# A change to a kernel

A Trainium2 kernel in Tile for eight cores. Each change is traced through the code before it is run; then its result is given, and at the end why.

## The inputs

From the reference program:

~~~python
kernel_name = 'mk_seq_postln_d1_jaxref_r4_80f470'
~~~

The reference program's inputs, by name, type and shape, before any split over the cores:

~~~text
L0_attn_x: bfloat16 [1, 4096, 256]
L0_attn_Wq: bfloat16 [256, 256]
L0_attn_Aq: bfloat16 [256, 8]
L0_attn_Bq: bfloat16 [8, 256]
L0_attn_Wk: bfloat16 [256, 256]
L0_attn_Ak: bfloat16 [256, 8]
L0_attn_Bk: bfloat16 [8, 256]
L0_attn_Wv: bfloat16 [256, 256]
L0_attn_Av: bfloat16 [256, 8]
L0_attn_Bv: bfloat16 [8, 256]
L0_attn_Wp: bfloat16 [256, 256]
L0_ffn_Wg: bfloat16 [256, 8]
L0_ffn_W1: bfloat16 [8, 256, 1024]
L0_ffn_b1: bfloat16 [8, 1024]
L0_ffn_W2: bfloat16 [8, 1024, 256]
L0_ffn_b2: bfloat16 [8, 256]
~~~

## The kernel

This version passes the check below. Lines that stand in the diff are not repeated here, as marked.

~~~python
import numpy as np
import ml_dtypes
import concourse.bass as bass
import concourse.tile as tile
from concourse import mybir
F32 = mybir.dt.float32
BF16 = mybir.dt.bfloat16
U32 = mybir.dt.uint32
ALU = mybir.AluOpType
ACT = mybir.ActivationFunctionType
AX = mybir.AxisListType
ENG = mybir.EngineType
GROUP = [list(range(8))]
T, D, H, E, HID = 4096, 256, 16, 8, 1024
CAP = 1076.0
SLOPES = [2.0 ** (-0.5 * (i + 1)) for i in range(H)]
WIN = [min(32, int(np.ceil(87.4 / s / 128.0))) for s in SLOPES]
def input_shard_spec():
# ... lines 19 to 32 stand in the diff
            budget -= self.pull(it)
    def pull(self, it):
        try:
            r = next(it[0])
        except StopIteration:
            self.items.remove(it)
            return 0
        if r < 0:
            it[1] = self.now - r
            return 0
        return r
    def drain(self, it):
        while it in self.items:
            self.pull(it)
    def drain_all(self):
        while self.items:
            self.drain(self.items[0])
def kernel(tc, ins, outs):
    nc = tc.nc
    bf = ml_dtypes.bfloat16
    pid = nc.partition_id()
    x, out = ins["L0_attn_x"], outs[0]
    p = np.arange(128)[:, None]
# ... lines 56 to 68 stand in the diff
    for a in range(4):
# ... lines 70 to 75 stand in the diff
    c_f = nc.inline_tensor(cf_np, name="c_f")
    from contextlib import ExitStack
    with ExitStack() as es:
        sb = lambda name, bufs=1: es.enter_context(tc.sbuf_pool(name=name, bufs=bufs))
        cst = sb("cst")
# ... lines 81 to 107 stand in the diff
                eng.dma_start(out=bnat[:, i, :], in_=ins["L0_attn_B" + "qkv"[i]][:, :])
        def load_piece(m, halves=1):
            xp[m] = xin.tile([128, 8, 256], BF16, name="xp")
# ... lines 111 to 142 stand in the diff
        def load_ffn():
            for e in range(0, 8, 2):
                nc.sync.dma_start(out=w1[:, e:e + 2], in_=ins["L0_ffn_W1"][e:e + 2].rearrange("e (k p) h -> p e k h", p=128))
            for e in range(0, 8, 2):
                nc.sync.dma_start(out=w2[:, e:e + 2], in_=ins["L0_ffn_W2"][e:e + 2].rearrange("e (c p) d -> p e c d", p=128))
        wgf = ctile([128, 2, 8], F32, "wgf")
        eps = ctile([128, 1], F32, "eps")
        nc.vector.memset(eps[:], -0.5)
        econ = ctile([128, 1], F32, "econ")
# ... lines 152 to 171 stand in the diff
                    nc.tensor.matmul(o, lhsT=wnat[n][:, ko, ki * 128:(ki + 1) * 128], rhs=identb, start=True, stop=(n == "p"), skip_group_check=True)
                    if n != "p":
                        nc.tensor.matmul(o, lhsT=bnat[:, i, ki * 128:(ki + 1) * 128], rhs=aT[:, i, ko * 128:(ko + 1) * 128], start=False, stop=True, skip_group_check=True)
            if n in "qk":
                for ki in range(2):
                    nc.vector.tensor_copy(
                        wT[n][:, ki, :].rearrange("p (s g a d) -> p s g a d", s=2, g=2, a=4),
                        ps[:, ki * 256:(ki + 1) * 256].rearrange("p (s a g d) -> p s g a d", s=2, g=2, a=4))
            else:
                nc.vector.tensor_copy(wT[n][:], ps[:].rearrange("p (k o) -> p k o", k=2))
# ... lines 182 to 203 stand in the diff
            xT = big.tile([128, 2, 512], BF16, name="xT%d" % nb)
            yield from tr4(xT, [xp[m][:, nb * 4 + k, :] for k in range(4)])
# ... lines 206 to 219 stand in the diff
                kt = m * 8 + nb * 4 + kk
                for z in range(2):
                    nc.vector.tensor_tensor(
# ... lines 223 to 229 stand in the diff
            groups = []
            nd = [[], []]
            for g in range(2):
                for kt in range(8 * qt):
                    for s in range(2):
                        for a in range(4):
                            if kt < WIN[8 * s + 2 * a + g]:
                                nd[g].append((s, kt, a))
# ... lines 238 to 245 stand in the diff
                        groups.append((r, [[(s, kt, a) for a in a0], [(s, kt, a) for a in a0]]))
            total = sum(len(b) for _, bl in groups for b in bl)
            st = {"started": [False, False], "done": 0, "total": total, "O": None, "qt": qt}
            return [(st, r, bl, i == len(groups) - 1) for i, (r, bl) in enumerate(groups)]
        def do_qk(st, r, bl, last):
            qt = st["qt"]
            for b in bl:
                for (s, kt, a) in b:
# ... lines 254 to 259 stand in the diff
            i = [0, 0]
            while i[0] < len(bl[0]) or i[1] < len(bl[1]):
                for g in range(2):
                    if i[g] >= len(bl[g]):
                        continue
                    s, kt, a = bl[g][i[g]]
                    e = i[g] + 1
# ... lines 267 to 275 stand in the diff
            c0 = 128 - wd
            if r is None:
                P = ppool.tile([128, 2, 4, 128], BF16, name="P")
            else:
                P = pdiag[r]
            lens = [len(b) for b in bl]
            if lens[0] == lens[1]:
                nb = lens[0]
                nc.scalar.activation(out=P[:, :, 0:nb, c0:128], in_=S[:, :, 0:nb * wd].rearrange("p g (n w) -> p g n w", w=wd), func=ACT.Exp, scale=0.25)
            else:
# ... lines 286 to 295 stand in the diff
                for (s, kt, a) in b:
                    f = proj.get(kt // 4)
                    if f is not None and f in fill.items:
                        fill.drain(f)
            if st["O"] is None:
                st["O"] = [pO.tile([128, 512], F32, name="O%d" % u) for u in range(2)]
            for g in range(2):
                for i, (s, kt, a) in enumerate(bl[g]):
# ... lines 304 to 310 stand in the diff
            st = wk.tile([128, 6], F32, name="st")
            nc.vector.bn_stats(out=st[:], in_=src)
            mv = wk.tile([128, 2], F32, name="mv")
            nc.vector.bn_aggr(out=mv[:], in_=st[:])
            rs = wk.tile([128, 1], F32, name="rs")
            nc.vector.tensor_scalar(out=rs[:], in0=mv[:, 1:2], scalar1=1e-5, scalar2=None, op0=ALU.add)
# ... lines 317 to 358 stand in the diff
            i8 = wk.tile([128, 8], U32, name="i8")
            nc.vector.max(out=v8[:], in_=lg[:])
            nc.vector.max_index(out=i8[:], in_max=v8[:], in_values=lg[:])
            i8f = wk.tile([128, 2], F32, name="i8f")
            nc.vector.tensor_copy(i8f[:], i8[:, 0:2])
            oh = wk.tile([128, 2, 8], F32, name="oh")
            for k in range(2):
                nc.vector.tensor_scalar(out=oh[:, k, :], in0=iota8, scalar1=i8f[:, k:k + 1], scalar2=None, op0=ALU.is_equal)
            ohs = wk.tile([128, 8], BF16, name="ohs")
            nc.vector.tensor_tensor(out=ohs[:], in0=oh[:, 0, :], in1=oh[:, 1, :], op=ALU.add)
            allh = wk.tile([128, 8, 8], BF16, name="allh")
            with tc.collective(replica_groups=GROUP, shared_outs=[allh[:]], sems=1) as cc:
# ... lines 371 to 378 stand in the diff
            nc.vector.reciprocal(gt[:, 0:1], gt[:, 0:1])
            nc.vector.tensor_tensor(out=gt[:, 1:2], in0=df[:], in1=gt[:, 0:1], op=ALU.mult)
# ... lines 381 to 442 stand in the diff
                (recv,) = cc.sems
# ... lines 444 to 487 stand in the diff
            S[i] = do_qk(*G[i])
        for i in range(len(G)):
            P = do_exp(S.pop(i), *G[i])
            if i + 2 < len(G):
                S[i + 2] = do_qk(*G[i + 2])
            do_av(P, *G[i])
            if G[i][3]:
                boundary(G[i][0])
            fill.step(400)
        fill.drain_all()
~~~

## The check

Each version is built for the chip and then run in the instruction-level simulator with its race detector on. The run must end, and the outputs must be finite and agree with the reference within bounds. A version can fail by a data race, a semaphore race, a deadlock, NaN or inf, wrong values, a read of memory that it has not written, or a refusal by the build. The simulator fills memory that was never written with NaN and refuses most reads of bytes that still belong to an earlier tile. Tile gives a tile its slot at its first write; tiles of one tag take their slots in the order in which the code first writes them, while other ready work may be reordered; a deadlock over slots is found when the kernel is built.

## Change 1, to the kernel above

~~~diff
--- before.py
+++ after.py
@@ -19,14 +19,15 @@
     return {}
 class Fill:
     def __init__(self):
-        self.items, self.now = [], 0
+        self.items, self.now, self.banks = [], 0, 0
     def add(self, gen):
         it = [gen, 0]
         self.items.append(it)
         return it
     def step(self, budget):
         self.now += 1
-        while budget > 0:
+        self.banks = 0
+        while budget > 0 and self.banks < 2:
             it = next((i for i in self.items if i[1] <= self.now), None)
             if it is None:
                 return
@@ -56,13 +57,14 @@
     t16 = np.arange(16)[None, :]
     mc_np = np.zeros((8, 128, 24), np.float32)
     for c in range(8):
-        mc_np[c, :, :16] = (8 * t16 + c >= p)
+        mc_np[c, :, :16] = -1e5 * (8 * t16 + c < p)
         mc_np[c, :, 16:16 + c] = 1.0
     c_mc = nc.inline_tensor(mc_np.astype(bf), name="c_mc")
     j = (np.arange(32)[None, :] * 128 + np.arange(128)[:, None]).astype(np.float64)
     w_np = np.exp(-j[:, :, None] * np.array(SLOPES)[None, None, :])
     w_np = np.where(w_np < 1.2e-38, 0.0, w_np).astype(np.float32).reshape(128, 512)
-    cb_np = np.zeros((128, 128 + 264), np.float32)
+    cb_np = np.zeros((128, 520), np.float32)
+    cb_np[:, 392:520] = np.arange(128)[None]
     cb_np[:, 0:128] = np.eye(128)
     cb_np[:, 128:256] = (np.arange(128)[:, None] < np.arange(128)[None, :])
     cb_np[:, 256:384] = 1.0
@@ -70,6 +72,8 @@
         cb_np[:, 384 + a] = ((np.arange(128) % 64) // 16 == a)
     c_b = nc.inline_tensor(cb_np.astype(bf), name="c_b")
     c_w = nc.inline_tensor(w_np.astype(bf), name="c_w")
+    sel_np = np.kron(np.eye(8), np.ones((1, 128))).astype(np.float32)
+    c_sel = nc.inline_tensor(sel_np.astype(bf), name="c_sel")
     cf_np = np.zeros((128, 136), np.float32)
     cf_np[:, 0:128] = np.eye(128)
     cf_np[:, 128:136] = np.arange(8)[None]
@@ -81,27 +85,47 @@
         big = sb("big")
         xin = sb("xin", 2)
         wk = sb("wk", 2)
-        ppool = sb("ppool", 4)
+        ppool = sb("ppool", 3)
+        pb = sb("pb", 2)
+        one = sb("one", 1)
         pS = es.enter_context(tc.psum_pool(name="pS", bufs=2))
         pO = es.enter_context(tc.psum_pool(name="pO", bufs=1))
         pM = es.enter_context(tc.psum_pool(name="pM", bufs=2))
         es.enter_context(tc.manual_schedule(engines={ENG.PE, ENG.Activation}))
+        fill = Fill()
+        wide = {"on": False, "half": None, "n": 0}
+        def mm(dt=F32):
+            fill.banks += 1
+            if wide["on"] and dt == F32:
+                wide["n"] += 1
+                if wide["n"] % 3:
+                    if wide["half"] is None:
+                        wide["half"] = pS.tile([128, 2, 512], F32, name="S")
+                        h = wide["half"][:, 0, :]
+                    else:
+                        h = wide["half"][:, 1, :]
+                        wide["half"] = None
+                    return h
+            return pM.tile([128, 512], dt, name="mm")
         def ctile(shape, dt, name):
             return cst.tile(shape, dt, name=name)
-        cb = ctile([128, 392], BF16, "cb")
+        pdiag = [big.tile([128, 2, 4, 128], BF16, name="pd%d" % i) for i in range(8)]
+        cb = ctile([128, 520], BF16, "cb")
         nc.sync.dma_start(out=cb[:], in_=c_b[:, :])
+        iota128 = cb[:, 392:520]
         identb, ustrict, ones_b, bdm = cb[:, 0:128], cb[:, 128:256], cb[:, 256:384], cb[:, 384:388]
         xl = ctile([128, 4, 256], BF16, "xl")
         xq = x[0].rearrange("(q t c) d -> c t q d", t=128, c=8)
         xv = x[0].rearrange("(m k p) d -> m p k d", p=128, k=8)
         xp = [None] * 4
-        wnat = {}
-        for n in "qkvp":
-            wnat[n] = ctile([128, 2, 256], BF16, "wn" + n)
+        hpt = big.tile([128, 4, 8, 256], BF16, name="hp")
+        hp = [hpt[:, i] for i in range(4)]
+        wnat = {n: hpt[:, 0, 2 * i:2 * i + 2, :] for i, n in enumerate("qkvp")}
+        xlT = hpt[:, 1, 0:4, :].rearrange("p (k a) n -> p k (a n)", k=2)
         anat = ctile([128, 2, 3, 8], BF16, "anat")
         bnat = ctile([8, 3, 256], BF16, "bnat")
         def load_w(eng, n):
-            eng.dma_start(out=wnat[n][:], in_=ins["L0_attn_W" + n][:, :].rearrange("(k p) i -> p k i", p=128))
+            eng.dma_start(out=wnat[n], in_=ins["L0_attn_W" + n][:, :].rearrange("(k p) i -> p k i", p=128))
         def load_ab(eng, i):
             with nc.allow_non_contiguous_dma(reason="small lora factors"):
                 eng.dma_start(out=anat[:, :, i, :], in_=ins["L0_attn_A" + "qkv"[i]][:, :].rearrange("(k p) r -> p k r", p=128))
@@ -111,32 +135,41 @@
             n = 8 // halves
             for h in range(halves):
                 nc.sync.dma_start(out=xp[m][:, h * n:(h + 1) * n], in_=xv[m][:, h * n:(h + 1) * n])
+        for i in range(8):
+            nc.gpsimd.memset(pdiag[i][:], 0.0)
+        load_w(nc.sync, "k")
         load_ab(nc.scalar, 1)
-        load_w(nc.scalar, "k")
-        load_ab(nc.gpsimd, 0)
+        load_ab(nc.scalar, 0)
         xp[0] = xin.tile([128, 8, 256], BF16, name="xp")
         nc.sync.dma_start(out=xp[0][:, 0:4], in_=xv[0][:, 0:4])
-        load_w(nc.scalar, "q")
+        load_w(nc.sync, "q")
         nc.sync.dma_start(out=xl[:], in_=xq[bass.ds(pid, 1)].rearrange("o t q d -> (o t) q d"))
-        load_ab(nc.gpsimd, 2)
-        load_w(nc.scalar, "v")
-        wtab = ctile([128, 32, 16], BF16, "wtab")
-        nc.scalar.dma_start(out=wtab[:], in_=c_w[:, :].rearrange("p (k h) -> p k h", h=16))
+        load_ab(nc.scalar, 2)
+        load_w(nc.sync, "v")
+        wtab = ctile([128, 8, 16], BF16, "wtab")
+        nc.scalar.dma_start(out=wtab[:], in_=c_w[:, 0:128].rearrange("p (k h) -> p k h", h=16))
         nc.sync.dma_start(out=xp[0][:, 4:8], in_=xv[0][:, 4:8])
         mc = ctile([128, 24], BF16, "mc")
         nc.gpsimd.dma_start(out=mc[:], in_=c_mc[bass.ds(pid, 1)].rearrange("o p t -> (o p) t"))
         mask, cless = mc[:, 0:16], mc[:, 16:24]
+        xk = ctile([128, 3, 256], BF16, "xk")
+        xo = x[0].rearrange("(m k p) d -> k p m d", p=128, k=8)
+        nc.sync.dma_start(out=xk[:], in_=xo[bass.ds(pid, 1)].rearrange("o p m d -> (o p) m d")[:, 1:4, :])
+        wo = ctile([128, 3, 16], BF16, "wo")
+        with nc.allow_non_contiguous_dma(reason="small"):
+            nc.scalar.dma_start(out=wo[:], in_=c_w[:, :].rearrange("p (m k h) -> k p m h", k=8, h=16)[bass.ds(pid, 1)].rearrange("o p m h -> (o p) m h")[:, 1:4, :])
         load_w(nc.sync, "p")
-        load_piece(1)
         cf = ctile([128, 136], F32, "cf")
         nc.sync.dma_start(out=cf[:], in_=c_f[:, :])
         ident, iota8 = cf[:, 0:128], cf[:, 128:136]
         wg = ctile([128, 2, 8], BF16, "wg")
-        b1n = ctile([64, 128], BF16, "b1n")
+        b1n = ctile([8, 1024], BF16, "b1n")
+        sel = ctile([8, 8, 128], BF16, "sel")
+        nc.sync.dma_start(out=sel[:], in_=c_sel[:, :].rearrange("p (e n) -> p e n", e=8))
         b2n = ctile([8, 256], BF16, "b2n")
         with nc.allow_non_contiguous_dma(reason="small"):
             nc.sync.dma_start(out=wg[:], in_=ins["L0_ffn_Wg"][:, :].rearrange("(k p) e -> p k e", p=128))
-        nc.sync.dma_start(out=b1n[:], in_=ins["L0_ffn_b1"][:, :].rearrange("e (c p) -> (e c) p", p=128))
+        nc.sync.dma_start(out=b1n[:], in_=ins["L0_ffn_b1"][:, :])
         nc.sync.dma_start(out=b2n[:], in_=ins["L0_ffn_b2"][:, :])
         w1 = big.tile([128, 8, 2, 1024], BF16, name="w1")
         w2 = big.tile([128, 8, 8, 256], BF16, name="w2")
@@ -152,20 +185,29 @@
         nc.vector.memset(econ[:], float(np.e))
         warm = ctile([128, 1], F32, "warm")
         nc.scalar.activation(out=warm[:], in_=eps[:], func=ACT.Exp)
-        KT = [big.tile([128, 4096], BF16, name="KT%d" % s) for s in range(2)]
-        V = big.tile([128, 32, 16, 17], BF16, name="V")
+        KT = [big.tile([128, 1024], BF16, name="KT%d" % s) for s in range(2)]
+        V = big.tile([128, 8, 16, 17], BF16, name="V")
+        kvs = big.tile([128, 3, 528], BF16, name="kvs")
+        kva = [big.tile([128, 8, 528], BF16, name="kva%d" % m) for m in range(3)]
+        def K_of(s, g, kt):
+            if kt < 8:
+                return KT[s][64 * g:64 * g + 64, kt * 128:(kt + 1) * 128]
+            return kva[kt // 8 - 1][64 * g:64 * g + 64, kt % 8, s * 128:(s + 1) * 128]
+        def V_of(u, kt, h):
+            if kt < 8:
+                return V[64 * u:64 * u + 64, kt, h, :]
+            return kva[kt // 8 - 1][64 * u:64 * u + 64, kt % 8, 256 + 17 * h:273 + 17 * h]
         Qbd = [big.tile([128, 4, 4, 128], BF16, name="Qbd%d" % s) for s in range(2)]
-        pdiag = [big.tile([128, 2, 4, 128], BF16, name="pd%d" % i) for i in range(8)]
         aT = ctile([8, 3, 256], BF16, "aT")
         wT = {n: ctile([128, 2, 256], BF16, "wT" + n) for n in "qkvp"}
         def prep_a(i):
-            ps = pM.tile([128, 512], F32, name="mm")
+            ps = mm()
             for k in range(2):
                 nc.tensor.matmul(ps[0:8, k * 128:(k + 1) * 128], lhsT=anat[:, k, i, :], rhs=identb, start=True, stop=True)
             nc.vector.tensor_scalar(out=aT[:, i, :], in0=ps[0:8, 0:256], scalar1=2.0, scalar2=None, op0=ALU.mult)
         def prep_w(n):
             i = "qkvp".index(n)
-            ps = pM.tile([128, 512], F32, name="mm")
+            ps = mm()
             for ki in range(2):
                 for ko in range(2):
                     o = ps[:, ki * 256 + ko * 128: ki * 256 + (ko + 1) * 128]
@@ -182,22 +224,19 @@
         def tr4(dst, srcs):
             nn = len(srcs)
             for k in range(2):
-                ps = pM.tile([128, 512], BF16, name="mm")
+                ps = mm(BF16)
                 for n in range(nn):
                     nc.tensor.transpose(ps[:, n * 128:(n + 1) * 128], srcs[n][:, k * 128:(k + 1) * 128], identb)
                 nc.vector.tensor_copy(dst[:, k, 0:nn * 128], ps[:, 0:nn * 128])
                 yield 270
-        def do_q():
-            xlT = big.tile([128, 2, 512], BF16, name="xlT")
-            yield from tr4(xlT, [xl[:, q, :] for q in range(4)])
-            prep_w("q")
+        def q_heads(q0, nq):
             for s in range(2):
-                ps = pM.tile([128, 512], F32, name="mm")
+                ps = mm()
                 for k in range(2):
-                    nc.tensor.matmul(ps[:], lhsT=wT["q"][:, k, s * 128:(s + 1) * 128], rhs=xlT[:, k, :], start=(k == 0), stop=(k == 1))
-                for q in range(4):
+                    nc.tensor.matmul(ps[:, 0:nq * 128], lhsT=wT["q"][:, k, s * 128:(s + 1) * 128], rhs=xlT[:, k, q0 * 128:(q0 + nq) * 128], start=(k == 0), stop=(k == 1))
+                for q in range(nq):
                     nc.vector.tensor_tensor(
-                        out=Qbd[s][:, q], in0=ps[:, q * 128:(q + 1) * 128].unsqueeze(1).to_broadcast([128, 4, 128]),
+                        out=Qbd[s][:, q0 + q], in0=ps[:, q * 128:(q + 1) * 128].unsqueeze(1).to_broadcast([128, 4, 128]),
                         in1=bdm.unsqueeze(2).to_broadcast([128, 4, 128]), op=ALU.mult)
                 yield 530
         def project(m, nb, mid=None):
@@ -206,14 +245,14 @@
             if mid:
                 mid()
             for s in range(2):
-                ps = pM.tile([128, 512], F32, name="mm")
+                ps = mm()
                 for k in range(2):
                     nc.tensor.matmul(ps[:], lhsT=wT["k"][:, k, s * 128:(s + 1) * 128], rhs=xT[:, k, :], start=(k == 0), stop=(k == 1))
                 nc.vector.tensor_copy(KT[s][:, m * 1024 + nb * 512: m * 1024 + (nb + 1) * 512], ps[:])
                 kdone[2 * m + nb] = kdone.get(2 * m + nb, 0) + 1
                 yield 530
             for kk in range(0, 4, 2):
-                ps = pM.tile([128, 512], F32, name="mm")
+                ps = mm()
                 for z in range(2):
                     for k in range(2):
                         nc.tensor.matmul(ps[:, z * 256:(z + 1) * 256], lhsT=xT[:, k, (kk + z) * 128:(kk + z + 1) * 128], rhs=wT["v"][:, k, :], start=(k == 0), stop=(k == 1))
@@ -223,7 +262,27 @@
                         out=V[:, kt + z, :, 0:16], in0=ps[:, z * 256:(z + 1) * 256].rearrange("p (h d) -> p h d", h=16),
                         in1=wtab[:, kt + z, :].unsqueeze(2).to_broadcast([128, 16, 16]), op=ALU.mult)
                 yield 530
-        fill = Fill()
+        def own_tiles():
+            xT = big.tile([128, 2, 512], BF16, name="xT2")
+            yield from tr4(xT, [xk[:, m, :] for m in range(3)])
+            for s in range(2):
+                ps = mm()
+                for k in range(2):
+                    nc.tensor.matmul(ps[:, 0:384], lhsT=wT["k"][:, k, s * 128:(s + 1) * 128], rhs=xT[:, k, 0:384], start=(k == 0), stop=(k == 1))
+                nc.vector.tensor_copy(kvs[:, :, s * 128:(s + 1) * 128], ps[:, 0:384].rearrange("p (m n) -> p m n", m=3))
+                yield 400
+            for m in range(3):
+                ps = mm()
+                for k in range(2):
+                    nc.tensor.matmul(ps[:, 0:256], lhsT=xT[:, k, m * 128:(m + 1) * 128], rhs=wT["v"][:, k, :], start=(k == 0), stop=(k == 1))
+                nc.vector.tensor_tensor(
+                    out=kvs[:, m, 256:528].rearrange("p (h d) -> p h d", d=17)[:, :, 0:16], in0=ps[:, 0:256].rearrange("p (h d) -> p h d", h=16),
+                    in1=wo[:, m, :].unsqueeze(2).to_broadcast([128, 16, 16]), op=ALU.mult)
+                with tc.collective(replica_groups=GROUP, shared_outs=[kva[m][:]], sems=1) as cc:
+                    (recv,) = cc.sems
+                    cc.remote_dma_broadcast_einops(kva[m][:], kvs[:, m, :], remote_sem=recv, repeat="R p f -> S p R f")
+                    cc.wait_inc(recv, 16, acquire=[kva[m][:]])
+                yield 270
         proj = {}
         kdone = {}
         def attention_groups(qt):
@@ -238,8 +297,7 @@
             n = max(len(nd[0]), len(nd[1]))
             for i in range(0, n, 4):
                 groups.append((None, [nd[0][i:i + 4], nd[1][i:i + 4]]))
-            for s in range(2):
-                for r in range(8):
+            for s, r in [(s, 4 * hf + r) for hf in range(2) for s in range(2) for r in range(4)]:
                     kt = 8 * qt + r
                     a0 = [a for a in range(4) if kt < WIN[8 * s + 2 * a + 1]]
                     if a0:
@@ -254,6 +312,9 @@
                     f = proj.get(kt // 4)
                     while f is not None and f in fill.items and kdone.get(kt // 4, 0) < 2:
                         fill.pull(f)
+            if qt:
+                fill.drain(proj["own"])
+                fill.drain(proj["q"])
             S = pS.tile([128, 2, 512], F32, name="S")
             wd = 128 if r is None else 128 - 16 * r
             c0 = 128 - wd
@@ -267,9 +328,14 @@
                     while e < len(bl[g]) and bl[g][e][:2] == (s, kt) and bl[g][e][2] == bl[g][e - 1][2] + 1:
                         e += 1
                     nc.tensor.matmul(S[:, g, i[g] * wd:e * wd].rearrange("p (n w) -> p n w", w=wd),
-                                     lhsT=KT[s][64 * g:64 * g + 64, kt * 128:(kt + 1) * 128],
-                                     rhs=Qbd[s][64 * g:64 * g + 64, qt, a:a + e - i[g], c0:128], start=True, stop=True, skip_group_check=True)
+                                     lhsT=K_of(s, g, kt),
+                                     rhs=Qbd[s][64 * g:64 * g + 64, qt, a:a + e - i[g], c0:128], start=True, stop=(r is None), skip_group_check=True)
                     i[g] = e
+            if r is not None:
+                nb = len(bl[0])
+                for g in range(2):
+                    nc.tensor.matmul(S[:, g, 0:nb * wd].rearrange("p (n w) -> p n w", w=wd)[:, :, 0:16], lhsT=identb,
+                                     rhs=mask.unsqueeze(1).to_broadcast([128, nb, 16]), start=False, stop=True, skip_group_check=True)
             return S
         def do_exp(S, st, r, bl, last):
             wd = 128 if r is None else 128 - 16 * r
@@ -286,10 +352,6 @@
                 for g in range(2):
                     if lens[g]:
                         nc.scalar.activation(out=P[:, g, 0:lens[g], c0:128], in_=S[:, g, 0:lens[g] * wd].rearrange("p (n w) -> p n w", w=wd), func=ACT.Exp, scale=0.25)
-            if r is not None:
-                nb = lens[0]
-                dg = P[:, :, 0:nb, c0:c0 + 16]
-                nc.gpsimd.tensor_tensor(out=dg, in0=dg, in1=mask.unsqueeze(1).unsqueeze(1).to_broadcast([128, 2, nb, 16]), op=ALU.mult)
             return P
         def do_av(P, st, r, bl, last):
             for b in bl:
@@ -304,7 +366,7 @@
                     h = 8 * s + 2 * a + g
                     st["done"] += 1
                     for u in range(2):
-                        nc.tensor.matmul(st["O"][u][:, h * 17:(h + 1) * 17], lhsT=P[64 * u:64 * u + 64, g, i, :], rhs=V[64 * u:64 * u + 64, kt, h, :],
+                        nc.tensor.matmul(st["O"][u][:, h * 17:(h + 1) * 17], lhsT=P[64 * u:64 * u + 64, g, i, :], rhs=V_of(u, kt, h),
                                          start=not st["started"][u], stop=(st["done"] == st["total"]), skip_group_check=True)
                         st["started"][u] = True
         def layernorm(src, dst):
@@ -317,42 +379,62 @@
             nc.gpsimd.tensor_tensor(out=rs[:], in0=rs[:], in1=eps[:], op=ALU.pow)
             nc.vector.tensor_scalar(out=dst, in0=src, scalar1=mv[:, 0:1], scalar2=rs[:], op0=ALU.subtract, op1=ALU.mult)
         srun = ctile([128, 4, 8], BF16, "srun")
-        b1T = ctile([128, 64], F32, "b1T")
-        st_qt = {}
+        bt = {}
+        PE, DV, AC = nc.tensor, nc.vector, nc.scalar
+        pe_n = [PE.shape_register(e) for e in range(8)]
+        dv_n2 = [DV.shape_register(e) for e in range(8)]
+        dv_n4 = [DV.shape_register(8 + e) for e in range(8)]
+        ac_n4 = [AC.shape_register(e) for e in range(8)]
+        ac_n8 = [AC.shape_register(8 + e) for e in range(8)]
+        xg = big.tile([128, 8, 2, 128], BF16, name="xg")
+        oh_t = big.tile([128, 8, 128], BF16, name="oh_t")
+        dw = big.tile([128, 8, 128], BF16, name="dw")
+        ct_t = big.tile([128, 8, 128], BF16, name="ct_t")
+        yT = big.tile([128, 8, 2, 128], BF16, name="yT")
+        yy = big.tile([128, 8, 256], BF16, name="yy")
+        nc.gpsimd.memset(yT[:], 0.0)
         def post(qt, O):
-            o0 = wk.tile([128, 272], F32, name="o0")
-            nc.vector.tensor_copy(o0[:], O[0][:, 0:272])
-            o1 = wk.tile([128, 16, 17], F32, name="o1")
+            tail = qt == 3
+            o0 = one.tile([128, 272], F32, name="o0")
+            (nc.scalar.copy if tail else nc.vector.tensor_copy)(o0[:], O[0][:, 0:272])
+            o1 = one.tile([128, 16, 17], F32, name="o1")
             nc.vector.tensor_tensor(out=o1[:].rearrange("p h d -> p (h d)"), in0=o0[:], in1=O[1][:, 0:272], op=ALU.add)
             rl = wk.tile([128, 16], F32, name="rl")
             nc.vector.reciprocal(rl[:], o1[:, :, 16])
-            on = wk.tile([128, 16, 16], BF16, name="on")
+            on = one.tile([128, 16, 16], BF16, name="on")
             nc.vector.tensor_tensor(out=on[:], in0=o1[:, :, 0:16], in1=rl[:].unsqueeze(2).to_broadcast([128, 16, 16]), op=ALU.mult)
             yield -3
-            oT = wk.tile([128, 2, 128], BF16, name="oT")
-            yield from tr4(oT, [on[:].rearrange("p h d -> p (h d)")])
+            oT = one.tile([128, 2, 128], BF16, name="oT")
+            ps = mm(BF16)
+            for k in range(2):
+                nc.tensor.transpose(ps[:, k * 128:(k + 1) * 128], on[:].rearrange("p h d -> p (h d)")[:, k * 128:(k + 1) * 128], identb)
+            nc.vector.tensor_copy(oT[:], ps[:, 0:256].rearrange("p (k t) -> p k t", k=2))
+            yield 140
             yield -1
-            ps = pM.tile([128, 512], F32, name="mm")
+            ps = mm()
             for k in range(2):
                 nc.tensor.matmul(ps[:, 0:256], lhsT=oT[:, k, :], rhs=wT["p"][:, k, :], start=(k == 0), stop=(k == 1))
+            r1 = one.tile([128, 256], F32, name="r1")
+            nc.vector.tensor_tensor(out=r1[:], in0=ps[:, 0:256], in1=xl[:, qt, :], op=ALU.add)
             yield 270
-            r1 = wk.tile([128, 256], F32, name="r1")
-            nc.vector.tensor_tensor(out=r1[:], in0=ps[:, 0:256], in1=xl[:, qt, :], op=ALU.add)
-            x1 = wk.tile([128, 256], F32, name="x1")
-            layernorm(r1[:], x1[:])
-            yield -5
-            ps = pM.tile([128, 512], F32, name="mm")
-            for k in range(2):
-                nc.tensor.transpose(ps[:, k * 128:(k + 1) * 128], x1[:, k * 128:(k + 1) * 128], ident)
-            x1Tf = wk.tile([128, 2, 128], F32, name="x1Tf")
-            x1T = wk.tile([128, 2, 128], BF16, name="x1T")
-            nc.vector.tensor_copy(x1Tf[:], ps[:, 0:256].rearrange("p (k t) -> p k t", k=2))
-            nc.vector.tensor_copy(x1T[:], x1Tf[:])
+            yield -2
+            ps = mm()
+            for k in range(2):
+                nc.tensor.transpose(ps[:, k * 128:(k + 1) * 128], r1[:, k * 128:(k + 1) * 128], ident)
+            r1T = one.tile([128, 2, 128], F32, name="r1T")
+            nc.vector.tensor_copy(r1T[:], ps[:, 0:256].rearrange("p (k t) -> p k t", k=2))
+            st = wk.tile([128, 6], F32, name="st")
+            nc.vector.bn_stats(out=st[:], in_=r1[:])
+            mv = wk.tile([128, 2], F32, name="mv")
+            nc.vector.bn_aggr(out=mv[:], in_=st[:])
+            rs = wk.tile([128, 1], F32, name="rs")
+            nc.vector.tensor_scalar(out=rs[:], in0=mv[:, 1:2], scalar1=1e-5, scalar2=None, op0=ALU.add)
+            nc.gpsimd.tensor_tensor(out=rs[:], in0=rs[:], in1=eps[:], op=ALU.pow)
             yield 600
-            yield -2
-            ps = pM.tile([128, 512], F32, name="mm")
-            for k in range(2):
-                nc.tensor.matmul(ps[:, 0:8], lhsT=x1Tf[:, k, :], rhs=wgf[:, k, :], start=(k == 0), stop=(k == 1))
+            yield -1
+            ps = mm()
+            for k in range(2):
+                nc.tensor.matmul(ps[:, 0:8], lhsT=r1T[:, k, :], rhs=wgf[:, k, :], start=(k == 0), stop=(k == 1))
             lg = wk.tile([128, 8], F32, name="lg")
             nc.vector.tensor_copy(lg[:], ps[:, 0:8])
             v8 = wk.tile([128, 8], F32, name="v8")
@@ -371,8 +453,22 @@
                 (recv,) = cc.sems
                 cc.remote_dma_broadcast_einops(allh[:], ohs[:], remote_sem=recv, repeat="R p f -> S p R f")
                 cc.wait_inc(recv, 16, acquire=[allh[:]])
+            x1b = pb.tile([128, 256], BF16, name="x1b")
+            nc.vector.tensor_scalar(out=x1b[:], in0=r1[:], scalar1=mv[:, 0:1], scalar2=rs[:], op0=ALU.subtract, op1=ALU.mult)
+            yield 100
+            yield -3
+            ps = mm()
+            nc.tensor.matmul(ps[:, 0:8], lhsT=ustrict, rhs=ohs[:], start=True, stop=True, skip_group_check=True)
+            nc.tensor.matmul(ps[:, 8:16], lhsT=ones_b, rhs=ohs[:], start=True, stop=True, skip_group_check=True)
+            ci = wk.tile([1, 8], mybir.dt.int32, name="ci")
+            nc.vector.tensor_scalar(out=ci[:], in0=ps[0:1, 8:16], scalar1=1.0, scalar2=128.0, op0=ALU.max, op1=ALU.min)
+            rk = wk.tile([128, 8], F32, name="rk")
+            nc.vector.scalar_tensor_tensor(out=rk[:], in0=ps[:, 0:8], scalar=1.0, in1=ohs[:], op0=ALU.add, op1=ALU.mult)
+            rkb = wk.tile([128, 8], BF16, name="rkb")
+            nc.vector.tensor_scalar(out=rkb[:], in0=rk[:], scalar1=-1.0, scalar2=None, op0=ALU.add)
+            nc.vector.tensor_tensor(out=oh_t[:], in0=iota128.unsqueeze(1).to_broadcast([128, 8, 128]), in1=rkb[:].unsqueeze(2).to_broadcast([128, 8, 128]), op=ALU.is_equal)
             df = wk.tile([128, 1], F32, name="df")
-            nc.vector.tensor_tensor(out=df[:], in0=v8[:, 1:2], in1=v8[:, 0:1], op=ALU.subtract)
+            nc.vector.tensor_scalar(out=df[:], in0=v8[:, 1:2], scalar1=v8[:, 0:1], scalar2=rs[:], op0=ALU.subtract, op1=ALU.mult)
             nc.gpsimd.tensor_tensor(out=df[:], in0=econ[:], in1=df[:], op=ALU.pow)
             gt = wk.tile([128, 2], F32, name="gt")
             nc.vector.tensor_scalar(out=gt[:, 0:1], in0=df[:], scalar1=1.0, scalar2=None, op0=ALU.add)
@@ -381,62 +477,138 @@
             wf = wk.tile([128, 8], F32, name="wf")
             nc.vector.tensor_scalar(out=wf[:], in0=oh[:, 0, :], scalar1=gt[:, 0:1], scalar2=None, op0=ALU.mult)
             nc.vector.scalar_tensor_tensor(out=wf[:], in0=oh[:, 1, :], scalar=gt[:, 1:2], in1=wf[:], op0=ALU.mult, op1=ALU.add)
-            sq = wk.tile([128, 8], BF16, name="sq")
-            with nc.allow_low_precision(reason="counts up to 8 are exact"):
-                nc.vector.tensor_reduce(out=sq[:], in_=allh[:].rearrange("p c e -> p e c"), op=ALU.add, axis=AX.X)
-            if qt == 0:
-                nc.vector.tensor_copy(srun[:, 0], sq[:])
-            elif qt < 3:
-                nc.vector.tensor_tensor(out=srun[:, qt], in0=srun[:, qt - 1], in1=sq[:], op=ALU.add)
-            cm = wk.tile([128, 8, 8], F32, name="cm")
-            nc.vector.tensor_tensor(out=cm[:], in0=allh[:], in1=cless.unsqueeze(2).to_broadcast([128, 8, 8]), op=ALU.mult)
-            own = wk.tile([128, 8], F32, name="own")
-            nc.vector.tensor_reduce(out=own[:], in_=cm[:].rearrange("p c e -> p e c"), op=ALU.add, axis=AX.X)
-            yield 200
-            yield -9
-            ps = pM.tile([128, 512], F32, name="mm")
-            nc.tensor.matmul(ps[:, 0:8], lhsT=ustrict, rhs=sq[:], start=True, stop=(qt == 0))
-            if qt:
-                nc.tensor.matmul(ps[:, 0:8], lhsT=ones_b, rhs=srun[:, qt - 1], start=False, stop=True)
-            nc.vector.tensor_tensor(out=own[:], in0=ps[:, 0:8], in1=own[:], op=ALU.add)
-            nc.vector.scalar_tensor_tensor(out=wf[:], in0=own[:], scalar=CAP, in1=wf[:], op0=ALU.is_lt, op1=ALU.mult)
-            st_qt[qt] = (x1, x1T, wf)
+            x1 = pb.tile([128, 256], F32, name="x1")
+            nc.vector.tensor_scalar(out=x1[:], in0=r1[:], scalar1=mv[:, 0:1], scalar2=rs[:], op0=ALU.subtract, op1=ALU.mult)
             yield 60
-            yield -2
-        def moe(qt):
-            x1, x1T, wf = st_qt[qt]
-            ps = pM.tile([128, 512], F32, name="mm")
-            nc.tensor.transpose(ps[0:8, 0:128], wf[:], ident)
-            yield 100
+            yield -3
+            why = "the counts are clamped to 1..128 just above"
+            _, nv = nc.values_load_multi_w_load_instructions(ci[0:1, 0:8], engines=(ENG.PE, ENG.DVE, ENG.Activation), min_val=1, max_val=128,
+                                                             skip_runtime_bounds_check_because=why)
+            for q in range(0, 8, 4):
+                sl = slice(q, q + 4)
+                PE.move_shape(pe_n[sl], [((1, n),) for n in nv[sl]])
+                DV.move_shape(dv_n2[sl], [((1, n), (128, 2)) for n in nv[sl]])
+                DV.move_shape(dv_n4[sl], [((1, n), (128, 4)) for n in nv[sl]])
+                AC.move_shape((ac_n4 if tail else ac_n8)[sl], [((1, n), (128, 4 if tail else 8)) for n in nv[sl]])
+            yield 600
+            hpv = hpt[:].rearrange("p a c n -> p (a c n)").rearrange("p (e c n) -> p e c n", e=8, c=8)
+            def gather(e0):
+                ps = mm()
+                psv = ps[:, :].rearrange("p (e k n) -> p e k n", e=2, k=2)
+                for e in (e0, e0 + 1):
+                    for k in range(2):
+                        nc.tensor.matmul(psv[:, e - e0, k, :].shape_from_register(pe_n[e]), lhsT=x1b[:, k * 128:(k + 1) * 128],
+                                         rhs=oh_t[:, e, :].shape_from_register(pe_n[e]), start=True, stop=True, skip_group_check=True)
+                    nc.vector.tensor_copy(xg[:, e].shape_from_register(dv_n2[e]), psv[:, e - e0].shape_from_register(dv_n2[e]))
+            def up(e):
+                for c4 in range(2):
+                    ps = mm()
+                    psv = ps[:, :].rearrange("p (c n) -> p c n", c=4)
+                    for cc in range(4):
+                        c = 4 * c4 + cc
+                        o = psv[:, cc, :].shape_from_register(pe_n[e])
+                        nc.tensor.matmul(o, lhsT=b1n[:, c * 128:(c + 1) * 128], rhs=sel[:, e, :].shape_from_register(pe_n[e]), start=True, stop=False, skip_group_check=True)
+                        for k in range(2):
+                            nc.tensor.matmul(o, lhsT=w1[:, e, k, c * 128:(c + 1) * 128],
+                                             rhs=xg[:, e, k, :].shape_from_register(pe_n[e]), start=False, stop=(k == 1), skip_group_check=True)
+                    h = hpv[:, e, 4 * c4:4 * c4 + 4, :]
+                    if tail:
+                        nc.scalar.activation(out=h.shape_from_register(ac_n4[e]), in_=psv.shape_from_register(ac_n4[e]), func=ACT.Gelu_apprx_tanh)
+                    else:
+                        nc.vector.tensor_copy(h.shape_from_register(dv_n4[e]), psv.shape_from_register(dv_n4[e]))
+                    yield 350
+            def down(e0):
+                ps = mm()
+                psv = ps[:, :].rearrange("p (e k n) -> p e k n", e=2, k=2)
+                for e in (e0, e0 + 1):
+                    for db in range(2):
+                        for c in range(8):
+                            nc.tensor.matmul(psv[:, e - e0, db, :].shape_from_register(pe_n[e]), lhsT=w2[:, e, c, db * 128:(db + 1) * 128],
+                                             rhs=hpv[:, e, c, :].shape_from_register(pe_n[e]), start=(c == 0), stop=(c == 7), skip_group_check=True)
+                    nc.vector.tensor_copy(yT[:, e].shape_from_register(dv_n2[e]), psv[:, e - e0].shape_from_register(dv_n2[e]))
+                    yield 480
+            def turn(e0):
+                ps = mm()
+                for e in (e0, e0 + 1):
+                    for db in range(2):
+                        o = (e - e0) * 256 + db * 128
+                        nc.tensor.matmul(ps[:, o:o + 128], lhsT=yT[:, e, db, :], rhs=identb, start=True, stop=True, skip_group_check=True)
+                (nc.scalar.copy if tail else nc.vector.tensor_copy)(yy[:, e0:e0 + 2, :], ps[:, :].rearrange("p (e d) -> p e d", e=2))
+            def weights():
+                sq = wk.tile([128, 8], BF16, name="sq")
+                with nc.allow_low_precision(reason="counts up to 8 are exact"):
+                    nc.vector.tensor_reduce(out=sq[:], in_=allh[:].rearrange("p c e -> p e c"), op=ALU.add, axis=AX.X)
+                if qt == 0:
+                    nc.vector.tensor_copy(srun[:, 0], sq[:])
+                elif qt < 3:
+                    nc.vector.tensor_tensor(out=srun[:, qt], in0=srun[:, qt - 1], in1=sq[:], op=ALU.add)
+                cm = wk.tile([128, 8, 8], F32, name="cm")
+                nc.vector.tensor_tensor(out=cm[:], in0=allh[:], in1=cless.unsqueeze(2).to_broadcast([128, 8, 8]), op=ALU.mult)
+                own = wk.tile([128, 8], F32, name="own")
+                nc.vector.tensor_reduce(out=own[:], in_=cm[:].rearrange("p c e -> p e c"), op=ALU.add, axis=AX.X)
+                ps = mm()
+                nc.tensor.matmul(ps[:, 0:8], lhsT=ustrict, rhs=sq[:], start=True, stop=(qt == 0))
+                if qt:
+                    nc.tensor.matmul(ps[:, 0:8], lhsT=ones_b, rhs=srun[:, qt - 1], start=False, stop=True)
+                nc.vector.tensor_tensor(out=own[:], in0=ps[:, 0:8], in1=own[:], op=ALU.add)
+                nc.vector.scalar_tensor_tensor(out=wf[:], in0=own[:], scalar=CAP, in1=wf[:], op0=ALU.is_lt, op1=ALU.mult)
+                nc.vector.tensor_tensor(out=dw[:], in0=identb.unsqueeze(1).to_broadcast([128, 8, 128]), in1=wf[:].unsqueeze(2).to_broadcast([128, 8, 128]), op=ALU.mult)
+                yield 60
+                yield -2
+                ps = mm()
+                nc.tensor.transpose(ps[0:8, 0:128], wf[:], ident)
+                nc.vector.tensor_copy(wfT[:], ps[0:8, 0:128])
+                for h in range(2):
+                    ps = mm()
+                    for q in range(4):
+                        e = 4 * h + q
+                        nc.tensor.matmul(ps[:, q * 128:(q + 1) * 128], lhsT=oh_t[:, e, :], rhs=dw[:, e, :], start=True, stop=True, skip_group_check=True)
+                    nc.vector.tensor_copy(ct_t[:, 4 * h:4 * h + 4, :], ps[:, :].rearrange("p (e t) -> p e t", e=4))
+                    yield 270
             wfT = wk.tile([8, 128], BF16, name="wfT")
-            nc.vector.tensor_copy(wfT[:], ps[0:8, 0:128])
-            ps = pM.tile([128, 512], F32, name="mm")
-            nc.tensor.matmul(ps[:, 0:256], lhsT=wfT[:], rhs=b2n[:], start=True, stop=True)
-            yield 140
-            acc = wk.tile([128, 256], F32, name="acc")
+            gather(0)
+            yield 120
+            if not tail:
+                for e in range(8):
+                    if e % 2 == 0 and e < 6:
+                        gather(e + 2)
+                        yield 120
+                    yield from up(e)
+                yield -1
+                for e in range(8):
+                    nc.scalar.activation(out=hpv[:, e].shape_from_register(ac_n8[e]), in_=hpv[:, e].shape_from_register(ac_n8[e]), func=ACT.Gelu_apprx_tanh)
+                yield -1
+                yield from weights()
+                for e in range(0, 8, 2):
+                    yield from down(e)
+                    if e:
+                        turn(e - 2)
+                        yield 260
+                yield -1
+                turn(6)
+                yield 260
+                yield -1
+            else:
+                for e in range(0, 10, 2):
+                    if e < 6:
+                        gather(e + 2)
+                    if e < 8:
+                        yield from up(e)
+                        yield from up(e + 1)
+                    if e == 4:
+                        yield from weights()
+                    if e >= 2:
+                        yield from down(e - 2)
+                    if e >= 4:
+                        turn(e - 4)
+                turn(6)
+            ps = mm()
+            nc.tensor.matmul(ps[:, 0:256], lhsT=wfT[:], rhs=b2n[:], start=True, stop=False, skip_group_check=True)
+            for e in range(8):
+                nc.tensor.matmul(ps[:, 0:256], lhsT=ct_t[:, e, :], rhs=yy[:, e, :], start=False, stop=(e == 7), skip_group_check=True)
+            acc = one.tile([128, 256], F32, name="acc")
             nc.vector.tensor_tensor(out=acc[:], in0=ps[:, 0:256], in1=x1[:], op=ALU.add)
-            hp = big.tile([128, 8, 8, 128], BF16, name="hp")
-            for e in range(8):
-                for cb in range(2):
-                    ps = pM.tile([128, 512], F32, name="mm")
-                    for c in range(4):
-                        for k in range(2):
-                            hc = (cb * 4 + c) * 128
-                            nc.tensor.matmul(ps[:, c * 128:(c + 1) * 128], lhsT=w1[:, e, k, hc:hc + 128], rhs=x1T[:, k, :], start=(k == 0), stop=(k == 1))
-                    nc.vector.tensor_tensor(out=hp[:, e, cb * 4:cb * 4 + 4, :], in0=ps[:].rearrange("p (c t) -> p c t", c=4),
-                                            in1=b1T[:, e * 8 + cb * 4: e * 8 + cb * 4 + 4].unsqueeze(2).to_broadcast([128, 4, 128]), op=ALU.add)
-                    yield 540
-            yield -2
-            for e in range(0, 8, 2):
-                nc.scalar.activation(out=hp[:, e:e + 2], in_=hp[:, e:e + 2], func=ACT.Gelu_apprx_tanh)
-            yield -3
-            for e in range(8):
-                ps = pM.tile([128, 512], F32, name="mm")
-                for c in range(8):
-                    nc.tensor.matmul(ps[:, 0:256], lhsT=hp[:, e, c, :], rhs=w2[:, e, c, :], start=(c == 0), stop=(c == 7))
-                nc.vector.scalar_tensor_tensor(out=acc[:], in0=ps[:, 0:256], scalar=wf[:, e:e + 1], in1=acc[:], op0=ALU.mult, op1=ALU.add)
-                yield 1050
-            ob = wk.tile([128, 256], BF16, name="ob")
+            ob = one.tile([128, 256], BF16, name="ob")
             layernorm(acc[:], ob[:])
             ob8 = wk.tile([128, 8, 256], BF16, name="ob8")
             with tc.collective(replica_groups=GROUP, shared_outs=[ob8[:]], sems=1) as cc:
@@ -444,44 +616,61 @@
                 cc.remote_dma_broadcast_einops(ob8[:], ob[:], remote_sem=recv, repeat="R p f -> S p R f")
                 cc.wait_inc(recv, 16, acquire=[ob8[:]])
             nc.sync.dma_start(out=out[0].rearrange("(q t c) d -> q t c d", t=128, c=8)[qt], in_=ob8[:])
+            yield 1200
+        wide["on"] = True
         p0 = project(0, 0)
         prep_a(1)
+        prep_a(0)
         next(p0), next(p0)
         prep_w("k")
-        prep_a(0)
+        prep_w("q")
+        for k in range(2):
+            ps = mm(BF16)
+            nc.tensor.transpose(ps[:, 0:128], xl[:, 0, k * 128:(k + 1) * 128], identb)
+            nc.vector.tensor_copy(xlT[:, k, 0:128], ps[:, 0:128])
         next(p0), next(p0)
-        for _ in do_q():
+        for _ in q_heads(0, 1):
             pass
-        prep_a(2)
-        prep_w("v")
-        proj[0] = fill.add(p0)
-        for i in range(8):
-            nc.gpsimd.memset(pdiag[i][:], 0.0)
+        wide["on"] = False
+        wide["half"] = None
+        def v_first():
+            prep_a(2)
+            prep_w("v")
+            yield 800
+            yield from p0
+        def q_rest():
+            for k in range(2):
+                ps = mm(BF16)
+                for q in range(1, 4):
+                    nc.tensor.transpose(ps[:, q * 128:(q + 1) * 128], xl[:, q, k * 128:(k + 1) * 128], identb)
+                nc.vector.tensor_copy(xlT[:, k, 128:512], ps[:, 128:512])
+                yield 200
+            yield from q_heads(1, 3)
+        proj[0] = fill.add(v_first())
         nc.gpsimd.tensor_copy(V[:, :, :, 16], wtab[:])
-        proj[1] = fill.add(project(0, 1))
+        nc.gpsimd.tensor_copy(kvs[:, :, 256:528].rearrange("p m (h d) -> p m h d", d=17)[:, :, :, 16], wo[:])
         def late_prep():
             nc.vector.tensor_copy(wgf[:], wg[:])
             prep_w("p")
-            ps = pM.tile([128, 512], F32, name="mm")
-            nc.tensor.matmul(ps[:, 0:64], lhsT=b1n[:], rhs=cb[0:64, 0:64], start=True, stop=True)
-            nc.vector.tensor_copy(b1T[:], ps[:, 0:64])
+            ps = mm()
+            for k in range(2):
+                nc.tensor.matmul(ps[:, 0:8], lhsT=ones_b, rhs=wg[:, k, :], start=(k == 0), stop=(k == 1))
+            for k in range(2):
+                nc.vector.scalar_tensor_tensor(out=wgf[:, k, :], in0=ps[:, 0:8], scalar=-1.0 / 256, in1=wgf[:, k, :], op0=ALU.mult, op1=ALU.add)
             yield 600
-        load_piece(2)
         load_ffn()
         fill.add(late_prep())
         def chain(*gens):
             for g in gens:
                 yield from g
-        for nb in range(2):
-            proj[2 + nb] = fill.add(project(1, nb))
+        proj["own"] = fill.add(own_tiles())
+        proj[1] = fill.add(project(0, 1))
+        proj["q"] = fill.add(q_rest())
         def boundary(st):
             qt = st["qt"]
-            if qt + 2 < 4:
-                if qt + 2 == 3:
-                    load_piece(3)
-                for nb in range(2):
-                    proj[2 * (qt + 2) + nb] = fill.add(project(qt + 2, nb))
-            fill.add(chain(post(qt, st["O"]), moe(qt)))
+            if qt == 3:
+                wide["on"] = True
+            fill.add(post(qt, st["O"]))
         G = [g for qt in range(4) for g in attention_groups(qt)]
         S = {}
         for i in range(2):
~~~

### Trace

1. The diff in order.
- `Fill`: adds `banks`, and a step stops after two `mm()` calls.
- Constants: mask becomes -1e5, `cb` is 520 wide with an iota, `c_sel` is new.
- Pools: `ppool` 3, new `pb` 2 and `one` 1. `mm()` draws on `pM`, or on halves of `S` when wide.
- `hpt` holds `wnat`, `xlT` and later the FFN hidden values.
- Loads: `xk`, `wo`, `sel`; `load_piece` calls go.
- `KT`, `V` keep 8 tiles; `kvs` and `kva` carry the other 24 by broadcast.
- Attention: diagonal groups reordered; the mask moves to a PE accumulation.
- `post`: router on unnormalized `r1`, gathered experts with shape registers, shared `xg`, `oh_t`, `yT`, `yy`.
- Startup and boundary order.

2. Key ownership. `xo` splits rows as `(m k p)`, so core `pid` holds rows `m*1024 + pid*128 + p`, tile `kt = 8*m + pid`, m = 1..3. `wo` uses the same split of `c_w`, and `K_of` reads `kva[kt // 8 - 1][..., kt % 8, ...]`, slot R being the sender. For kt = 21: `kva[1]`, slot 5, source m = 2, core 5. Column 16 of each head comes from the GpSimd copy out of `wo`, traced before `own_tiles` starts. `fill.drain(proj["own"])` runs in `do_qk` for every qt above 0, so the `wait_inc` on 16 with `acquire` precedes the first read. This closes.

3. First use of K, Q and V. The first two `next(p0)` finish the transposes, then `prep_w("k")` fills `wT["k"]`, and the next two set `kdone[0]` to 2. `q_heads(0, 1)` fills `Qbd[s][:, 0]` from `xlT[:, :, 0:128]`. qt 1 to 3 need `q_rest`, drained by name. V of tiles 0..3 comes from `v_first`, drained in `do_av`. Closed.

4. Mask accumulation. Question: does a `start=True` clear the bits that the mask matmul needs? The PSUM page of the Trainium skill says that a first matmul clears the bits over the whole bank on the quadrants it writes. A second segment in bank g would make the mask overwrite the first segment's scores. In a diagonal group `a0` is `kt < WIN[8*s+2*a+1]`; those windows rise (2, 3, 6, 11; then 22, 32, 32, 32), so `a0` is a suffix of 0..3 with one (s, kt). The inner `while` merges it into one matmul per g. Each g owns one 2 KiB bank. The mask then adds on columns 0..15 of each block. For t = 16r + t16, allowed means 8*t16 + c >= p, and the constant is -1e5 elsewhere; exp(-25000) is 0. Columns left of c0 in `pdiag[r]` stay at the memset zero, as c0 = 16r is fixed per buffer. Closed.

5. PSUM count and wide mode. `pS` takes 2 x 2 banks, `pO` 2, `pM` 2: eight. At the start n = 1..8 uses S tile 1 for `prep_a` twice, `pM`, S tile 2, `pM`, S tile 3. Each half is written and read before the next tile of the tag is needed. `wide["half"] = None` drops no pending work. Wide returns at boundary 3, when no `do_qk` remains.

6. Aliasing in `hpt`. `wnat["p"]` is `hpt[:, 0, 6:8]`, inside expert 1's hidden area. `late_prep` is second in the fill list and never yields a negative number; `q_rest`, last reader of `xlT`, is also ahead of every `post`. `step` takes the first ready item, so the old contents are consumed before `up` writes.

7. Shape registers and counts. `ci` is clamped to 1..128. `gather` writes n columns of `psv`, and `dv_n2` copies n columns; `up` reads n and writes n per chunk with `dv_n4` or `ac_n4`; the Gelu reads with `ac_n8`. `turn` reads all 128 columns of `yT`, which starts as zeros and later holds finite values; rows of `ct_t` at slots past the count are zero since `oh_t` is zero there. Non-tail moves `ac_n8`, tail moves `ac_n4`, each used only there. Bias: `sel[:, e, :]` picks row e of `b1n`, `start=True`, and two accumulating matmuls follow before the next chunk starts. Closed.

8. Two `post` generators at once share `oh_t`, `xg`, `hpt`, the registers and `srun`. Can post(1) overwrite them before post(0) ends? qt 1 has 13 off-diagonal groups (51 over 4) plus 11 diagonal: 24 steps. post(0) waits 13 steps before `move_shape`, runs `up` to about step 24, `down` to 37, and ends near 40. post(1) enters at 24 and is served only when post(0) waits or leaves budget: near 25, 28, 38, 39. By 40 it has only reached the `r1` part; `move_shape` is at least seven waits further. post(2) meets post(1) in the same pattern from step 54. `srun[:, qt - 1]` is therefore written first. Closed.

9. `O` has one slot. post(1)'s copies out of `O` may be traced after the next group's first `do_av`. PE then waits for a DVE copy that depends only on the old `O`; DVE is not in `manual_schedule`, so the ready copy can go ahead, and `o0` is free. No cycle shows.

10. Router. `wgf` has its column mean removed, so r1·wgf equals the normalized logit divided by `rs`. Order is unchanged for positive `rs`, and `df` is multiplied by `rs`. Rank and iota are at most 127, exact in BF16. `scalar_tensor_tensor` has one PSUM input. Closed.

11. SBUF bytes per partition. `cst` 17,612; `big` 168,032 (`pdiag` 16,384, `hpt` 16,384, w1 and w2 65,536, `KT` 4,096, `V` 4,352, `kvs` 3,168, `kva` 25,344, `Qbd` 8,192, `xT` 6,144, the FFN buffers 18,432); `xin` 8,192 with two slots, only one tile of which is ever made; `wk` about 10,752; `ppool` 6,144; `pb` 3,072; `one` 6,784. Sum about 220,600, against about 207,050 before. The SBUF page of the Trainium skill gives 229,376 active and about 212,992 after descriptor scratch. The sum fits the first and exceeds the second by about 7.6 KB, so a refusal for space is a real risk. How much scratch this build reserves is in no printed line.

12. Weighing. No race, ordering fault or wrong index was found. The riskiest new access is the shared `oh_t` and register reuse, closed by the count of waits in step 8, which rests on `next((i for i in self.items if i[1] <= self.now), None)`. The open point is space, decided by a reservation that is not printed. The forecast is a pass, held with limited confidence because of step 11.

Verdict before the run: it passes the check (chance of passing: 62 in 100).

### Result

The version was refused by the build.

~~~text
AssertionError: this matmul with shape_from_register operands is refused. Verified on hardware, with 128 partitions in rhs and in out at tile_position (0, 0): bf16 without a perf_mode; fp8 DoubleRow / DoubleRowSwInterleave without is_transpose. Got perf_mode=None, rhs dtype bfloat16, 8 partitions in rhs and 128 in out at (0, 0), is_transpose=false on TRN2
~~~

## Trying a fix

The build accepts a matmul with `shape_from_register` operands only with 128 partitions in rhs and in out. The refused one has a bfloat16 rhs on 8 partitions and an output on 128. That is the bias matmul in `up`: `lhsT=b1n[:, c * 128:(c + 1) * 128], rhs=sel[:, e, :].shape_from_register(pe_n[e])`. Change 1 makes both tiles 8 partitions high, `ctile([8, 1024], ...)` and `ctile([8, 8, 128], ...)`. The other register-shaped matmuls read `oh_t`, `xg` or `hpv`, each with 128 partitions, and the `b2n` matmul has no register shape. A repair that keeps the register shape must contract over 128 rows and still add only row e of the bias. Zero rows 8 to 127 in both operands do so. Padding only `sel` with zeros would leave unwritten rows in a 128-row `b1n`, which the matmul would read.

~~~diff
--- before.py
+++ after.py
@@ -73,5 +73,5 @@
     c_b = nc.inline_tensor(cb_np.astype(bf), name="c_b")
     c_w = nc.inline_tensor(w_np.astype(bf), name="c_w")
-    sel_np = np.kron(np.eye(8), np.ones((1, 128))).astype(np.float32)
+    sel_np = np.kron(np.eye(128, 8), np.ones((1, 128))).astype(np.float32)
     c_sel = nc.inline_tensor(sel_np.astype(bf), name="c_sel")
     cf_np = np.zeros((128, 136), np.float32)
@@ -164,11 +164,12 @@
         ident, iota8 = cf[:, 0:128], cf[:, 128:136]
         wg = ctile([128, 2, 8], BF16, "wg")
-        b1n = ctile([8, 1024], BF16, "b1n")
-        sel = ctile([8, 8, 128], BF16, "sel")
+        b1n = ctile([128, 1024], BF16, "b1n")
+        nc.vector.memset(b1n[:], 0.0)
+        sel = ctile([128, 8, 128], BF16, "sel")
         nc.sync.dma_start(out=sel[:], in_=c_sel[:, :].rearrange("p (e n) -> p e n", e=8))
         b2n = ctile([8, 256], BF16, "b2n")
         with nc.allow_non_contiguous_dma(reason="small"):
             nc.sync.dma_start(out=wg[:], in_=ins["L0_ffn_Wg"][:, :].rearrange("(k p) e -> p k e", p=128))
-        nc.sync.dma_start(out=b1n[:], in_=ins["L0_ffn_b1"][:, :])
+        nc.sync.dma_start(out=b1n[0:8], in_=ins["L0_ffn_b1"][:, :])
         nc.sync.dma_start(out=b2n[:], in_=ins["L0_ffn_b2"][:, :])
         w1 = big.tile([128, 8, 2, 1024], BF16, name="w1")
~~~

All operands of the bias matmul now span 128 partitions, and the zero rows leave its sum unchanged. The load of `b1n` waits for the memset through the dependency on one tile. Bytes per partition stay the same, since the small tiles already took their width on every partition. The refusal came while the code was traced, so the space total of step 11 or a fault in the register-shaped copies may still show. That keeps the chance moderate. Chance of passing: 56 in 100.

The patched version was refused by the build.

~~~text
ValueError: Not enough space for pool "pb" with 3 kb per partition, max_allocated=0 in MemoryType.SB. There was 1.9375 kb per partition left
Pool allocated at kernel.py:83
~~~

### A second try, on top of the first

The bias matmul is no longer refused; the space fault that it hid, the open point of step 11, now shows. Pool `pb` needs 3 kb, that is two slots of `x1b` (512 bytes) and `x1` (1,024), and 1.9375 kb or 1,984 bytes are left. Behind it `one` needs 6,784, so 9,856 bytes are wanted and 7,872 are missing. Change 1 adds both pools and the large FFN buffers. Two places hold slots that are not needed. `xin` keeps two 4,096-byte slots, though the calls of `load_piece` are gone and one `xp` is made. `ob8` holds two such slots in `wk`, yet each `post` writes it once, at its end. One slot for each frees 8,192 bytes, without splitting the gathered-expert buffers.

~~~diff
--- before.py
+++ after.py
@@ -84,5 +84,5 @@
         cst = sb("cst")
         big = sb("big")
-        xin = sb("xin", 2)
+        xin = sb("xin", 1)
         wk = sb("wk", 2)
         ppool = sb("ppool", 3)
@@ -612,5 +612,5 @@
             ob = one.tile([128, 256], BF16, name="ob")
             layernorm(acc[:], ob[:])
-            ob8 = wk.tile([128, 8, 256], BF16, name="ob8")
+            ob8 = one.tile([128, 8, 256], BF16, name="ob8")
             with tc.collective(replica_groups=GROUP, shared_outs=[ob8[:]], sems=1) as cc:
                 (recv,) = cc.sems
~~~

Before `pb`, 1,984 + 4,096 + 8,192 = 14,272 bytes are free. `pb` takes 3,072 and `one`, with `ob8`, 10,880, which leaves 320. The next broadcast into `ob8` must now follow the output DMA of the previous one; `shared_outs` should make the peers wait for that, as it already does for the reused `allh`. A fault later in the build or in the run, in the shape registers or the slot order, may still be hidden. Chance of passing: 60 in 100.

The patched version passed the check.

The run confirms that the zero-padded bias product builds and computes rightly and that the two freed slots make enough room; the patched version was not run on a chip. The patch cures both refusals for the check and keeps the gathered experts. It gives up the second `ob8` slot: a later broadcast can no longer land while the earlier output DMA still reads. By the bytes counted above each of the two slot hunks alone gains 4,096, which is less than the missing 7,872.

## Why change 1 failed

The rule comes from the builder's message: a bf16 matmul with `shape_from_register` operands and no `perf_mode` is accepted with 128 partitions in rhs and in out at tile position (0, 0). Before the change no matmul had such operands; the bias was transposed once into `b1T` and added by `nc.vector.tensor_tensor`.

The second rule is capacity: all SBUF pools that are open together must fit in one partition's usable SBUF, and each pool reserves `bufs` slots for a tag whether or not a second tile is made. The old pools stayed below that limit by the sum in step 11.

On a chip. The build refuses this version, so no program exists and nothing reaches a chip.

The trace in hindsight. Step 7 went wrong. It reached the bias product, wrote "`sel[:, e, :]` picks row e of `b1n`", and closed it on accumulation order and values. The operands' partition count was never set beside that of the other register-shaped matmuls. The two `ctile` lines print 8, and every neighbouring register-shaped operand has 128, so this product stood out as the odd one. The limit itself came with the message.

Step 11 had found the second fault, and step 12 still forecast a pass. Its sum exceeds the about 208 KiB that the SBUF page of the Trainium skill gives after descriptor scratch, and the first try's run showed the refusal for space. Step 11 had also noted that only one tile of `xin` is ever made, which was half of the 8,192 bytes that the second try freed.

To carry over. When a change gives matmul operands a run-time shape through `shape_from_register`, check for each such matmul, small bias products included, that rhs and out span 128 partitions, the bf16 form that this builder's message names as verified. When the sum of the SBUF pools that are open together exceeds the usable SBUF, forecast a refusal.
